# A change to a kernel

A Trainium2 kernel in raw Bass. Each change is traced through the code before it is run; then its result is given, and at the end why.

## The inputs

From the reference program:

~~~python
kernel_name = 'mk_sandwich_d1_jaxref_r4_866f90'
~~~

The reference program's inputs, by name, type and shape:

~~~text
L0_attn_hidden_states: float32 [8, 512, 512]
L0_attn_q_w: float32 [512, 512]
L0_attn_q_b: float32 [512]
L0_attn_k_w: float32 [32, 512]
L0_attn_k_b: float32 [32]
L0_attn_v_w: float32 [32, 512]
L0_attn_v_b: float32 [32]
L0_attn_o_w: float32 [512, 512]
L0_attn_o_b: float32 [512]
L0_ffn_router_weight: float32 [8, 512]
L0_ffn_gate_up_proj: float32 [8, 704, 512]
L0_ffn_down_proj: float32 [8, 512, 352]
L0_ffn_sh_gate_w: float32 [1408, 512]
L0_ffn_sh_up_w: float32 [1408, 512]
L0_ffn_sh_down_w: float32 [512, 1408]
L0_ffn_shared_gate_w: float32 [1, 512]
~~~

## The kernel

This version passes the check below. Parts that the changes do not touch are left out, as marked.

~~~python
import concourse.bass as bass
from concourse import mybir
from contextlib import ExitStack
F32 = mybir.dt.float32
F32R = mybir.dt.float32r
BF16 = mybir.dt.bfloat16
I32 = mybir.dt.int32
U32 = mybir.dt.uint32
ALU = mybir.AluOpType
ACT = mybir.ActivationFunctionType
AX_X = mybir.AxisListType.X
P = 128
S = 512
NB = 8
D = 512
C = D // P
QT = S // P
H = 16
HD = D // H
HG = P // HD
E = 8
# ... lines 22 to 27 left out
TS = 512
# ... lines 29 to 36 left out
        self.engine, self.sem, self.n = engine, sem, 0
# ... lines 38 to 41 left out
class InverseStd:
    STEPS = 4 * NEWTON + 1
# ... lines 44 to 51 left out
        self.bias = sb("bias" + name, [P, QT])
# ... lines 53 to 59 left out
    def await_stats(self, n, tiles=QT):
        self.nc.vector.wait_ge(self.row_six, QT * n + tiles)
    def aggregate(self, tiles=range(QT)):
        for i in tiles:
            last = self.nc.vector.bn_aggr(self.mean_var[:, i, :], self.stats[:, i, :])
        if tiles[-1] == QT - 1:
            last.then_inc(self.row_var, 1)
    def halve(self, n):
        self.nc.vector.wait_ge(self.row_var, 3 * n + 1)
        self.nc.vector.tensor_scalar(self.half[:], self.mean_var[:, :, 1], EPS, 0.5, ALU.add,
                                     ALU.mult).then_inc(self.row_var, 1)
    def shift_bits(self, n):
        self.nc.vector.wait_ge(self.row_var, 3 * n + 2)
        self.nc.vector.tensor_scalar(self.bits[:].bitcast(I32), self.half[:].bitcast(I32), 1, None,
                                     ALU.logical_shift_right).then_inc(self.row_var, 1)
    def guess(self, n):
        self.nc.vector.wait_ge(self.row_var, 3 * n + 3)
        self.nc.vector.tensor_scalar(self.t[:, 2, :].bitcast(I32), self.bits[:].bitcast(I32), -1.0, MAGIC,
                                     ALU.mult, ALU.add).then_inc(self.guessed, 1)
    def refine(self, n):
        zero, three_halves = self.constants[:, 0, :], self.constants[:, 1, :]
        a, b, y = self.t[:, 0, :], self.t[:, 1, :], self.t[:, 2, :]
        at = self.STEPS * n
        self.nc.gpsimd.wait_ge(self.guessed, n + 1)
        def step(out, in0, in1, op):
            nonlocal at
            at += 1
            self.nc.gpsimd.tensor_tensor(out, in0, in1, op).then_inc(self.newton, 1)
            self.nc.gpsimd.wait_ge(self.newton, at)
        for k in range(NEWTON):
            step(a, y, y, ALU.mult)
            step(b, a, self.half[:], ALU.mult)
            step(a, three_halves, b, ALU.subtract)
            y_next = self.rstd[:] if k == NEWTON - 1 else y
            step(y_next, y, a, ALU.mult)
        step(b, self.mean_var[:, :, 0], self.rstd[:], ALU.mult)
        self.nc.gpsimd.tensor_tensor(self.bias[:], zero, b, ALU.subtract).then_inc(self.ready, 1)
def build_attention(nc, x, wq, wvk, wo, wr, qb, vkb, ob, x1_out, xn_out, logits, idf, idb, mask, norm_constants):
    ctx = ExitStack()
    with ctx:
        def sb(name, shape, dt=F32):
            return ctx.enter_context(nc.sbuf_tensor("at_" + name, shape, dt))
        def sem(name):
            return ctx.enter_context(nc.semaphore("at_" + name))
        wq_s = [sb(f"wq{j}", [P, C, D], F32R) for j in range(2)]
        wvk_s = [sb(f"wvk{j}", [P, C, 2 * HD], F32R) for j in range(2)]
        wo_s = [sb(f"wo{j}", [P, C, D], F32R) for j in range(2)]
        wr_s = [sb(f"wr{j}", [P, C, R], F32R) for j in range(2)]
        qb_s = sb("qb", [P, C])
        vkb_s = sb("vkb", [2 * HD, 1])
        vks_s = sb("vks", [2 * HD, 1])
        vkbs_s = sb("vkbs", [2 * HD, 1])
        ob_s = sb("ob", [P, D])
        x_in = sb("x_in", [P, QT, D])
        x_res = sb("x_res", [P, QT, D])
        y = sb("y", [P, QT, D])
        xn2 = sb("xn2", [P, QT, D])
        xT = [sb(f"xT{j}", [P, C, S], F32R) for j in range(2)]
        vk = sb("vk", [2 * HD, S])
        vk_h = [sb(f"vk_h{j}", [2 * HD, S], F32R) for j in range(2)]
        q_h = [[sb(f"q_h{j}{r}", [P, S], F32R) for j in range(2)] for r in range(2)]
# ... lines 121 to 137 stand in the diff
        x_in_s, x_res_s = sem("x_in_s"), sem("x_res_s")
        q_moved = [sem(f"q_moved{c}") for c in range(C)]
        q_spilled = [sem(f"q_spilled{c}") for c in range(C)]
# ... lines 141 to 163 stand in the diff
            turn(0, True, False)
            with engine.Fori(1, NB - 1) as b:
                turn(b, False, False)
            turn(NB - 1, False, True)
        def seq(dram, b):
            return dram[bass.ds(b, 1)].rearrange("o p t d -> p (o t) d")
        @block.sync
        def _(sp):
            sp.dma_start(y[:], wq).then_inc(w_in, 16)
            sp.dma_start(xn2[:], wo).then_inc(w_in, 16)
            sp.dma_start(x_in[:], seq(x, 0)).then_inc(x_in_s, 16)
            sp.dma_start(x_res[:, :, 0:2 * HD], wvk).then_inc(w_in, 16)
            sp.dma_start(x_res[:, :, 2 * HD:2 * HD + R], wr).then_inc(w_in, 16)
            sp.dma_start(qb_s[:], qb).then_inc(b_in, 16)
            sp.dma_start(vkb_s[:], vkb).then_inc(b_in, 16)
            sp.dma_start(ob_s[:], ob.partition_broadcast(P)).then_inc(b_in, 16)
            def store_x1(n):
                sp.wait_ge(x1_ready, QT * n + QT)
                sp.dma_start(seq(x1_out, n), y[:]).then_inc(x1_stored, 16)
            def store_xn(n):
                sp.wait_ge(xn_ready, QT * n + QT)
                sp.dma_start(seq(xn_out, n), xn2[:]).then_inc(xn_stored, 16)
            def move_qkv(n):
                sp.wait_ge(qkv_lo, 5 * n + 1)
                for at, half in ((0, 0), (1, 0), (2, 1)):
                    sp.dma_start(Ks[HD * at:HD * at + HD, :].bitcast(F32),
                                 vk_h[half][HD:2 * HD, :].bitcast(F32)).then_inc(k_moved, 16)
                for c in range(C + 1):
                    if c < C:
                        sp.wait_ge(qkv_lo, 5 * n + 2 + c)
                        for half in range(2):
                            sp.dma_start(q_dram[half, c], q_h[c % 2][half][:].bitcast(F32)).then_inc(q_spilled[c], 16)
                    if c > 0:
                        sp.wait_ge(q_spilled[c - 1], 32 * n + 32)
                        for at, half in ((0, 0), (1, 1), (2, 0)):
                            sp.dma_start(Qs[HD * at:HD * at + HD, HG * (c - 1):HG * c, :].bitcast(F32),
                                         q_dram[half, c - 1].rearrange("(g d) t -> d g t", g=HG)
                                         ).then_inc(q_moved[c - 1], 16)
            move_qkv(0)
            sp.wait_ge(w_split, 4)
            sp.dma_start(x_res[:], seq(x, 0)).then_inc(x_res_s, 16)
            def turn(b, first, last):
                if not last:
                    sp.wait_ge(xT1_ps, C * b + C)
                    sp.dma_start(x_in[:], seq(x, b + 1)).then_inc(x_in_s, 16)
                if not first:
# ... lines 210 to 219 stand in the diff
            sp.wait_ge(x1_stored, 16 * NB)
            sp.wait_ge(xn_stored, 16 * NB)
        @block.tensor
        def _(pe):
            def split_product(out, w, x_, cols, xcols):
                n = 0
                for c in range(C):
                    for i, j in PASSES:
                        last = nc.tensor.matmul(out, w[i][:, c, cols], x_[j][:, c, xcols],
                                                start=(n == 0), stop=(n == 3 * C - 1))
                        n += 1
                return last
            def transpose_x(src, c, out, done):
                for t in range(QT):
                    last = nc.tensor.transpose(out[:, t * P:(t + 1) * P], src[:, t, c * P:(c + 1) * P], idf[:])
                last.then_inc(done, 1)
            def project_qkv(n, u, start=False):
                if u == 0:
# ... lines 238 to 249 stand in the diff
                pe.wait_ge(qkv_lo, 5 * n + 1)
                for j in range(QT):
# ... lines 252 to 267 stand in the diff
                pe.wait_ge(lgT_ready, n + 1)
                for t in range(QT):
                    last = nc.tensor.matmul(S_ps[2][:, t * R:(t + 1) * R], lgT[:, t * P:(t + 1) * P],
                                            idf[0:R, 0:R], start=True, stop=True)
                last.then_inc(lg_ps, 1)
            def turn(b, first, last):
                for s in range(H + 3):
                    if s < H:
                        if s == 0:
                            pe.wait_ge(k_moved, 48 * b + 48)
                            pe.wait_ge(v_ready, b + 1)
                            if not first:
# ... lines 280 to 313 stand in the diff
                    if s == H + 1 and not last:
                        for u in (2, 3, 4):
                            project_qkv(b + 1, u)
# ... lines 317 to 340 stand in the diff
                    pe.wait_ge(OT_lo, C * b + c + 1)
                    if c == 0 and not last:
# ... lines 343 to 359 stand in the diff
            dve.wait_ge(b_in, 48)
            nc.vector.memset(vks_s[HD:2 * HD, :], SCALE)
            nc.vector.memset(vks_s[0:HD, :], 1.0).then_inc(w_split, 1)
            dve.wait_ge(w_split, 1)
            nc.vector.tensor_tensor(vkbs_s[:], vkb_s[:], vks_s[:], ALU.mult).then_inc(w_split, 1)
            def whole_norm(k, n, src, ready):
                for i in range(QT):
                    dve.wait_ge(ready, QT * n + i + 1)
                    norm[k].row_stats(src, i)
                norm[k].await_stats(n)
                norm[k].aggregate()
                norm[k].halve(n)
                norm[k].shift_bits(n)
                norm[k].guess(n)
            def low_x(n, c, ps, hi_sem, lo_sem):
                dve.wait_ge(hi_sem, C * n + c + 1)
                nc.vector.tensor_tensor(xT[1][:, c, :], ps[:], xT[0][:, c, :].bitcast(F32),
                                        ALU.subtract).then_inc(lo_sem, 1)
            def low_qkv(n, u):
                dve.wait_ge(qkv_hi, 5 * n + u + 1)
                if u == 0:
                    nc.vector.tensor_copy(vk_h[0][:], vk[:]).then_inc(halved, 1)
                    dve.wait_ge(halved, n + 2)
                    nc.vector.tensor_tensor(vk_h[1][:], vk[:], vk_h[0][:].bitcast(F32),
# ... lines 384 to 390 stand in the diff
                dve.wait_ge(v_ps, n + 1)
                nc.vector.tensor_copy(V[:], T_ps[0][:, 0:QT * HD].rearrange("p (t d) -> p t d", t=QT)).then_inc(v_ready, 1)
            dve.wait_ge(x_in_s, 16)
            for i in range(QT):
                norm[0].row_stats(x_in, i)
            norm[0].await_stats(0)
            norm[0].aggregate()
            norm[0].halve(0)
            norm[0].shift_bits(0)
            norm[0].guess(0)
            dve.wait_ge(w_in, 64)
            for src, dst in ((y[:], wq_s), (xn2[:], wo_s), (x_res[:, :, 0:2 * HD], wvk_s),
                             (x_res[:, :, 2 * HD:2 * HD + R], wr_s)):
                last = nc.vector.tensor_copy(dst[0][:], src)
            last.then_inc(halved, 1)
            dve.wait_ge(halved, 1)
            for src, dst in ((y[:], wq_s), (xn2[:], wo_s), (x_res[:, :, 0:2 * HD], wvk_s),
                             (x_res[:, :, 2 * HD:2 * HD + R], wr_s)):
# ... lines 409 to 415 stand in the diff
            def take_projection(n):
                dve.wait_ge(x1_stored, 16 * n)
                dve.wait_ge(xn_ready, QT * n)
                dve.wait_ge(projected, QT * n + QT)
                for i in range(QT):
                    last = nc.vector.tensor_tensor(y[:, i, :], O_ps[i][:], ob_s[:], ALU.add)
                    last.then_inc(y_ready, 1)
            def take_logits(n):
# ... lines 424 to 502 stand in the diff
            def normalize(dst, src, k, n, i, done):
                act.wait_ge(norm[k].ready, n + 1)
                nc.scalar.activation(dst[:, i, :], src[:, i, :], ACT.Identity, bias=norm[k].bias[:, i:i + 1],
                                     scale=norm[k].rstd[:, i:i + 1]).then_inc(done, 1)
            def high_x(n, c, ps, ps_sem, hi_sem):
                act.wait_ge(ps_sem, C * n + c + 1)
                nc.scalar.activation(xT[0][:, c, :], ps[:], ACT.Copy).then_inc(hi_sem, 1)
            def high_qkv(n, u, start=False):
                act.wait_ge(qkv_ps, 5 * n + u + 1)
                if u == 0:
                    if start:
                        act.wait_ge(w_split, 2)
                    else:
                        act.wait_ge(k_moved, 48 * n)
                    nc.scalar.activation(vk[:], S_ps[0][0:2 * HD, :], ACT.Identity, bias=vkbs_s[:],
                                         scale=vks_s[:]).then_inc(qkv_hi, 1)
                else:
                    if u > 2:
# ... lines 521 to 557 stand in the diff
                            act.wait_ge(mixed, C * b + g - 1)
# ... lines 559 to 602 stand in the diff
                normalize(y, y, 1, NB - 1, i, y_normed)
            act.wait_ge(xn_stored, 16 * NB - 16)
# ... lines 605 to 630 stand in the diff
    with ctx:
        def sb(name, shape, dt=F32):
            return ctx.enter_context(nc.sbuf_tensor("ro_" + name, shape, dt))
        def sem(name):
            return ctx.enter_context(nc.semaphore("ro_" + name))
        first_place = sb("first_place", [P, E])
        slots_before = sb("slots_before", [P, E])
# ... lines 638 to 641 left out
        before = sb("before", [P, P], BF16)
        ones = sb("ones", [P, P], BF16)
# ... lines 644 to 652 left out
        tiles = [sb(f"tiles{k}", [P, E]) for k in range(2)]
# ... lines 654 to 664 left out
        constants, shifted, exponentials = sem("constants"), sem("shifted"), sem("exponentials")
# ... lines 666 to 674 left out
        def _(pool):
# ... lines 676 to 686 left out
        def _(act):
# ... lines 688 to 691 left out
        def _(pe):
# ... lines 693 to 703 left out
        def _(dve):
            steps = Steps(dve, own)
            dve.wait_ge(constants, 2)
            scores = logits[:, :, 0:E]
# ... lines 708 to 715 left out
            for k in range(2):
                src = prob if k == 0 else t2
# ... lines 718 to 782 left out
        self.nc, self.pe, self.rows, self.xT, self.act = nc, pe, rows, xT, act
# ... lines 784 to 810 left out
    def transpose_x(self, src, c, idf):
        ps = self.gate_up_ps[1 - c // 2][c % 2]
        for t in range(QT):
            last = self.nc.tensor.transpose(ps[:, t * P:(t + 1) * P], src[:, t, c * P:(c + 1) * P], idf[:])
        last.then_inc(self.s["xT_done"], 1)
def high_x(nc, n, c, xT, gate_up_ps, s):
    nc.scalar.wait_ge(s["xT_done"], C * n + c + 1)
    nc.scalar.activation(xT[0][:, c, :], gate_up_ps[1 - c // 2][c % 2][:], ACT.Copy).then_inc(s["xT_hi"], 1)
def low_x(nc, n, c, xT, gate_up_ps, s):
    nc.vector.wait_ge(s["xT_hi"], C * n + c + 1)
    nc.vector.tensor_tensor(xT[1][:, c, :], gate_up_ps[1 - c // 2][c % 2][:], xT[0][:, c, :].bitcast(F32),
                            ALU.subtract).then_inc(s["xT_lo"], 1)
# ... lines 823 to 843 left out
def build_experts(nc, xn, gu, dn, ys, token_of_slot, tile_expert, idf):
    ctx = ExitStack()
    with ctx:
        def sb(name, shape, dt=F32):
            return ctx.enter_context(nc.sbuf_tensor("ex_" + name, shape, dt))
        def sem(name):
            return ctx.enter_context(nc.semaphore("ex_" + name))
# ... lines 851 to 857 left out
        index = [sb(f"index{r}", [P, QT], U32) for r in range(2)]
        xT = [sb(f"xT{j}", [P, C, TS], F32R) for j in range(2)]
# ... lines 860 to 862 left out
        bank = [ctx.enter_context(nc.psum_tensor(f"ex_bank{i}", [P, 512], F32)) for i in range(8)]
# ... lines 864 to 871 left out
        def piece(which, k, src, halves, j=None):
# ... lines 873 to 882 left out
        def _(sp):
# ... lines 884 to 901 left out
        def _(pool):
# ... lines 903 to 920 left out
        def _(pe):
# ... lines 922 to 960 left out
        def _(act):
# ... lines 962 to 984 left out
        def _(dve):
# ... lines 986 to 1001 left out
def build_shared(nc, xn, shg, shu, shd, ys, x1, out, gate, weight, slot, idf, norm_constants):
    ctx = ExitStack()
    with ctx:
        def sb(name, shape, dt=F32):
            return ctx.enter_context(nc.sbuf_tensor("sh_" + name, shape, dt))
        def sem(name):
            return ctx.enter_context(nc.semaphore("sh_" + name))
# ... lines 1009 to 1013 left out
        x_in = sb("x_in", [P, QT, D])
        xT = [sb(f"xT{j}", [P, C, TS], F32R) for j in range(2)]
# ... lines 1016 to 1019 left out
        index = sb("index", [P, 2, QT], U32)
        scales = sb("scales", [P, 3, QT])
        norm = InverseStd(nc, sb, sem, "", norm_constants)
        bank = [ctx.enter_context(nc.psum_tensor(f"sh_bank{i}", [P, 512], F32)) for i in range(8)]
# ... lines 1024 to 1026 left out
        x_in_s, x1_in, stored = sem("x_in_s"), sem("x1_in"), sem("stored")
# ... lines 1028 to 1039 left out
        def _(sp):
# ... lines 1041 to 1061 left out
        def _(pe):
# ... lines 1063 to 1090 left out
        def _(act):
# ... lines 1092 to 1102 left out
            def normalize(b):
                for i in range(QT):
                    act.wait_ge(norm.ready, b + 1)
                    nc.scalar.activation(f[:, i, :], f[:, i, :], ACT.Identity, bias=norm.bias[:, i:i + 1],
                                         scale=norm.rstd[:, i:i + 1]).then_inc(normed, 1)
            def turn(b, last, begun=0):
# ... lines 1109 to 1117 left out
                for i in range(QT):
                    act.wait_ge(s["out_done"], QT * b + i + 1)
                    nc.scalar.activation(f[:, i, :], out_ps[i][:], ACT.Copy,
                                         scale=scales[:, 2, i:i + 1]).then_inc(s["out_taken"], 1)
# ... lines 1122 to 1127 left out
        def _(dve):
# ... lines 1129 to 1171 left out
        def _(pool):
# ... lines 1173 to 1188 left out
def build_constants(nc, idf, idb, mask, norm_constants):
    with nc.semaphore("made") as made, nc.Block() as block:
        @block.gpsimd
        def _(pool):
# ... lines 1193 to 1204 left out
def build_layer(nc, x, wq, wvk, wo, wr, qb, vkb, ob, gu, dn, shg, shu, shd, out):
# ... lines 1206 to 1210 left out
    with ExitStack() as ctx:
        def sb(name, shape, dt=F32):
            return ctx.enter_context(nc.sbuf_tensor(name, shape, dt))
        idf, idb, mask = sb("idf", [P, P]), sb("idb", [P, P], BF16), sb("mask", [P, P], BF16)
# ... lines 1215 to 1256 left out
~~~

## The check

Each version is built for the chip and then run in the instruction-level simulator with its race detector on. The run must end, and the outputs must be finite and agree with the reference within bounds. A version can fail by a data race, a semaphore race, a deadlock, NaN or inf, wrong values, a read of memory that it has not written, or a refusal by the build. The simulator fills memory that was never written with NaN and refuses most reads of bytes that still belong to an earlier tile. The race detector takes semaphore waits and drains, with what follows from them, as order. Queue order serves between TensorE's matmuls and transposes, except in the row-tile case below; on another engine it does not order a compute instruction's write after an earlier compute instruction's read, whatever the distance. It also counts as data races, when nothing orders them, two engines on one PSUM bank and 32-partition quadrant, reads included; two matmuls from different row tiles of one tiling mode into one bank and quadrant; and two Pool instructions in which different Q7 cores both read or both write the same 16 partitions, the cores being counted from each operand's start partition. A wait on an engine's compute instruction covers its earlier compute instructions. Most reads of SBUF or PSUM bytes last written under another tensor's name are refused, padding included.

## Change 1, to the kernel above

~~~diff
--- before.py
+++ after.py
@@ -121,17 +121,21 @@
         Qs = sb("Qs", [3 * HD, H, S], F32R)
         Ks = sb("Ks", [3 * HD, S], F32R)
         V = sb("V", [P, QT, HD])
+        ones_f = sb("ones_f", [P, QT, HD])
         PW = QT * (QT + 1) // 2 * P
-        Pb = [sb(f"P{r}", [P, PW]) for r in range(3)]
+        minus_max = [sb(f"minus_max{r}", [P, QT, P], F32R) for r in range(3)]
         PT = [sb(f"PT{r}", [P, HG, PW]) for r in range(2)]
         OT = [sb(f"OT{j}", [P, C, S], F32R) for j in range(2)]
         nmax = sb("nmax", [P, 3, QT])
-        rsum = sb("rsum", [P, 3, QT])
-        rinv = sb("rinv", [P, 3, QT])
+        over_sum = sb("over_sum", [P, S])
+        mixed_f = sb("mixed_f", [P, S])
+        ones = sb("ones", [P, P], F32R)
         norm = [InverseStd(nc, sb, sem, f"_{of}", norm_constants) for of in ("x", "projection", "x1")]
         lgT = y[0:R, 0, :]
         bank = [ctx.enter_context(nc.psum_tensor(f"at_bank{i}", [P, 512], F32)) for i in range(8)]
-        S_ps, T_ps, A_ps = bank[0:4], bank[4:7], bank[7]
+        S_ps, T_ps = bank[0:3], bank[4:7]
+        sum_ps, A_ps = bank[3], bank[7]
+        X_ps = bank[0:4]
         O_ps = [bank[4], bank[5], bank[6], bank[7]]
         w_in, w_split = sem("w_in"), sem("w_split")
         b_in = sem("b_in")
@@ -141,23 +145,22 @@
         k_moved = sem("k_moved")
         q_dram = nc.dram_tensor("q_dram", (2, C, P, S), F32, kind="Internal").ap()
         x1_stored, xn_stored = sem("x1_stored"), sem("xn_stored")
-        scores, transposed, mixed, projected = sem("scores"), sem("transposed"), sem("mixed"), sem("projected")
+        scores, shifted, mixed, projected = sem("scores"), sem("shifted"), sem("mixed"), sem("projected")
         xT1_ps, qkv_ps, v_ps, xT2_ps = sem("xT1_ps"), sem("qkv_ps"), sem("v_ps"), sem("xT2_ps")
         rt_ps, lg_ps = sem("rt_ps"), sem("lg_ps")
-        halved, inverted = sem("halved"), sem("inverted")
-        max_ready, p_scaled, xT1_lo, xT2_lo, OT_lo = (sem("max_ready"), sem("p_scaled"), sem("xT1_lo"),
-                                                      sem("xT2_lo"), sem("OT_lo"))
+        halved, inverted, mixed_taken = sem("halved"), sem("inverted"), sem("mixed_taken")
+        max_ready, xT1_lo, xT2_lo, OT_lo = sem("max_ready"), sem("xT1_lo"), sem("xT2_lo"), sem("OT_lo")
         qkv_lo, v_ready, y_ready, lg_ready = sem("qkv_lo"), sem("v_ready"), sem("y_ready"), sem("lg_ready")
-        p_ready, pt_ready, xT1_hi, xT2_hi, OT_hi = (sem("p_ready"), sem("pt_ready"), sem("xT1_hi"),
-                                                    sem("xT2_hi"), sem("OT_hi"))
+        pt_ready, xT1_hi, xT2_hi, OT_hi = sem("pt_ready"), sem("xT1_hi"), sem("xT2_hi"), sem("OT_hi")
         qkv_hi, x_normed, y_normed, xn_ready, lgT_ready = (sem("qkv_hi"), sem("x_normed"), sem("y_normed"),
                                                            sem("xn_ready"), sem("lgT_ready"))
-        x1_ready = sem("x1_ready")
-        POFF = [i * (i + 1) // 2 * P for i in range(QT)]
-        TBANK = [(0, 0), (1, 0), (2, 0), (1, (QT - 1) * P)]
+        x1_ready, diagonal_ready, ones_ready = sem("x1_ready"), sem("diagonal_ready"), sem("ones_ready")
+        S_UNITS = [((2, 0), (0, (QT - 1) * P)), ((3, 0),), ((1, 0),)]
+        T_UNITS = [((0, 0),), ((1, 0), (3, (QT - 1) * P)), ((2, 0),)]
         TOFF = [0, QT * P, 2 * QT * P, (2 * QT - 1) * P]
+        TFROM = [0, QT * P, 2 * QT * P]
         TW = [QT * P, QT * P, 2 * P]
-        TFROM = [0, QT * P, 2 * QT * P]
+        UNIT_PS = [S_ps[0], S_ps[1], S_ps[2], S_ps[0], S_ps[1]]
         AV_STEP = [HG * g + HG + 2 for g in range(C)]
         block = ctx.enter_context(nc.Block())
         def turns(engine, turn):
@@ -210,10 +213,11 @@
                     sp.wait_ge(x1_ready, QT * b)
                     sp.dma_start(x_res[:], seq(x, b)).then_inc(x_res_s, 16)
                     store_x1(b - 1)
+                if not last:
+                    sp.wait_ge(shifted, 3 * H * b + 3 * H)
+                    move_qkv(b + 1)
+                if not first:
                     store_xn(b - 1)
-                if not last:
-                    sp.wait_ge(scores, H * QT * b + H * QT)
-                    move_qkv(b + 1)
             turns(sp, turn)
             store_x1(NB - 1)
             store_xn(NB - 1)
@@ -238,12 +242,12 @@
                     pe.wait_ge(xT1_lo, C * n + C)
                     if start:
                         pe.wait_ge(w_split, 4)
-                if u == 4:
-                    pe.wait_ge(qkv_lo, 5 * n + 1)
+                if u >= 3:
+                    pe.wait_ge(qkv_lo, 5 * n + u - 2)
                 if u == 0:
                     last = split_product(S_ps[0][0:2 * HD, :], wvk_s, xT, slice(0, 2 * HD), slice(0, S))
                 else:
-                    last = split_product(S_ps[u % 4][:], wq_s, xT, slice((u - 1) * P, u * P), slice(0, S))
+                    last = split_product(UNIT_PS[u][:], wq_s, xT, slice((u - 1) * P, u * P), slice(0, S))
                 last.then_inc(qkv_ps, 1)
             def transpose_v(n):
                 pe.wait_ge(pt_ready, 3 * H * n)
@@ -252,16 +256,17 @@
                     last = nc.tensor.matmul(T_ps[0][:, j * HD:(j + 1) * HD], vk[0:HD, j * P:(j + 1) * P],
                                             idf[0:HD, 0:HD], start=True, stop=True)
                 last.then_inc(v_ps, 1)
+            pe.wait_ge(ones_ready, 2)
             pe.wait_ge(x_normed, QT)
             for c in range(C):
-                transpose_x(x_in, c, S_ps[c], xT1_ps)
+                transpose_x(x_in, c, X_ps[c], xT1_ps)
             for u in range(5):
                 project_qkv(0, u, True)
             transpose_v(0)
-            def transpose_xn(n):
+            def transpose_xn(n, chunks):
                 pe.wait_ge(xn_ready, QT * n + QT)
-                for c in range(C):
-                    transpose_x(xn2, c, S_ps[c], xT2_ps)
+                for c in chunks:
+                    transpose_x(xn2, c, X_ps[c], xT2_ps)
             def route(n):
                 pe.wait_ge(xT2_lo, C * n + C)
                 split_product(S_ps[0][0:R, :], wr_s, xT, slice(0, R), slice(0, S)).then_inc(rt_ps, 1)
@@ -280,34 +285,39 @@
                                 pe.wait_ge(lg_ready, b - 1)
                         if s % HG == 0:
                             pe.wait_ge(q_moved[s // HG], 48 * b + 48)
-                        for i in range(QT):
+                        for u, tiles in enumerate(S_UNITS):
                             if s > 0:
-                                pe.wait_ge(p_ready, H * QT * b + QT * (s - 1) + i + 1)
-                            n = (i + 1) * P
-                            nc.tensor.matmul(S_ps[i][:, 0:n], Qs[:, s, i * P:(i + 1) * P], Ks[:, 0:n],
-                                             start=True, stop=False)
-                            nc.tensor.matmul(S_ps[i][:, i * P:n], idb[:], mask[:],
-                                             start=False, stop=True).then_inc(scores, 1)
+                                pe.wait_ge(max_ready, 3 * H * b + 3 * (s - 1) + u + 1)
+                            for i, col in tiles:
+                                n = (i + 1) * P
+                                nc.tensor.matmul(S_ps[u][:, col:col + n], Qs[:, s, i * P:(i + 1) * P], Ks[:, 0:n],
+                                                 start=True, stop=False)
+                                lastt = nc.tensor.matmul(S_ps[u][:, col + i * P:col + n], idb[:], mask[:],
+                                                         start=False, stop=True)
+                            lastt.then_inc(scores, 1)
                     if s == H and not last:
                         pe.wait_ge(x_normed, QT * b + 2 * QT)
-                        pe.wait_ge(p_ready, H * QT * b + H * QT)
+                        pe.wait_ge(max_ready, 3 * H * b + 3 * H)
+                        pe.wait_ge(mixed_taken, C * b + C - 1)
                         for c in range(C):
-                            transpose_x(x_in, c, S_ps[c], xT1_ps)
+                            transpose_x(x_in, c, X_ps[c], xT1_ps)
                     if 2 <= s < H + 2:
                         h = s - 2
-                        pe.wait_ge(p_scaled, H * b + h + 1)
-                        for tb, tiles in ((0, (0,)), (1, (1, 3)), (2, (2,))):
+                        pe.wait_ge(diagonal_ready, H * b + h + 1)
+                        for tb, tiles in enumerate(T_UNITS):
                             if h > 0:
                                 pe.wait_ge(pt_ready, 3 * H * b + 3 * (h - 1) + tb + 1)
                             elif not first:
                                 pe.wait_ge(y_ready, QT * b)
-                            for j in tiles:
-                                for i in range(j, QT):
-                                    col = TBANK[j][1] + (i - j) * P
-                                    src = POFF[i] + j * P
-                                    lastt = nc.tensor.transpose(T_ps[tb][:, col:col + P],
-                                                                Pb[h % 3][:, src:src + P], idf[:])
-                            lastt.then_inc(transposed, 1)
+                            for j, col in tiles:
+                                n = (QT - j) * P
+                                nc.tensor.matmul(T_ps[tb][:, col:col + n], Ks[:, j * P:(j + 1) * P], Qs[:, h, j * P:S],
+                                                 start=True, stop=False)
+                                nc.tensor.matmul(T_ps[tb][:, col:col + P], mask[:], idb[:], start=False, stop=False)
+                                lastt = nc.tensor.matmul(T_ps[tb][:, col:col + n], ones[:],
+                                                         minus_max[h % 3][:, j:QT, :].rearrange("p i k -> p (i k)"),
+                                                         start=False, stop=True)
+                            lastt.then_inc(shifted, 1)
                     if s == H and not last:
                         project_qkv(b + 1, 0)
                         project_qkv(b + 1, 1)
@@ -317,24 +327,20 @@
                     if s in AV_STEP:
                         g = AV_STEP.index(s)
                         pe.wait_ge(pt_ready, 3 * H * b + 3 * HG * (g + 1))
-                        if not first:
-                            if g == 0:
-                                pe.wait_ge(y_ready, QT * b)
                         if g > 0:
-                            pe.wait_ge(OT_lo, C * b + g)
-                        for j in range(QT):
-                            for k in range(HG):
-                                lastt = nc.tensor.matmul(
-                                    A_ps[HD * k:HD * k + HD, j * P:S], V[:, j, :],
-                                    PT[g % 2][:, k, TOFF[j]:TOFF[j] + (QT - j) * P],
-                                    start=(j == 0), stop=(j == QT - 1), tile_position=(0, HD * k))
+                            pe.wait_ge(mixed_taken, C * b + g)
+                        for weights, out in ((V, A_ps), (ones_f, sum_ps)):
+                            for j in range(QT):
+                                for k in range(HG):
+                                    lastt = nc.tensor.matmul(
+                                        out[HD * k:HD * k + HD, j * P:S], weights[:, j, :],
+                                        PT[g % 2][:, k, TOFF[j]:TOFF[j] + (QT - j) * P],
+                                        start=(j == 0), stop=(j == QT - 1), tile_position=(0, HD * k))
                         lastt.then_inc(mixed, 1)
                 if not first:
                     if not last:
                         pe.wait_ge(qkv_lo, 5 * b + 10)
-                    else:
-                        pe.wait_ge(p_ready, H * QT * b + H * QT)
-                    transpose_xn(b - 1)
+                    transpose_xn(b - 1, range(C - 1))
                 if not last:
                     transpose_v(b + 1)
                 for c in range(C):
@@ -343,17 +349,18 @@
                         pe.wait_ge(v_ready, b + 2)
                     for i in range(QT):
                         if c == 0 and i == QT - 1:
-                            pe.wait_ge(OT_lo, C * b + C)
+                            pe.wait_ge(mixed_taken, C * b + C)
                         for n, (j, k) in enumerate(PASSES):
                             lastt = nc.tensor.matmul(O_ps[i][:], OT[j][:, c, i * P:(i + 1) * P], wo_s[k][:, c, :],
                                                      start=(c == 0 and n == 0), stop=(c == C - 1 and n == 2))
                         if c == C - 1:
                             lastt.then_inc(projected, 1)
                 if not first:
+                    transpose_xn(b - 1, [C - 1])
                     route(b - 1)
             turns(pe, turn)
             pe.wait_ge(lg_ready, NB - 1)
-            transpose_xn(NB - 1)
+            transpose_xn(NB - 1, range(C))
             route(NB - 1)
         @block.vector
         def _(dve):
@@ -384,7 +391,7 @@
                                             ALU.subtract).then_inc(qkv_lo, 1)
                 else:
                     r = (u - 1) % 2
-                    nc.vector.scalar_tensor_tensor(out=q_h[r][1][:], in0=S_ps[u % 4][:], scalar=qb_s[:, u - 1:u],
+                    nc.vector.scalar_tensor_tensor(out=q_h[r][1][:], in0=UNIT_PS[u][:], scalar=qb_s[:, u - 1:u],
                                                    in1=q_h[r][0][:].bitcast(F32), op0=ALU.add,
                                                    op1=ALU.subtract).then_inc(qkv_lo, 1)
             def take_v(n):
@@ -409,7 +416,7 @@
                 last = nc.vector.tensor_tensor(dst[1][:], src, dst[0][:].bitcast(F32), ALU.subtract)
             last.then_inc(w_split, 2)
             for c in range(C):
-                low_x(0, c, S_ps[c], xT1_hi, xT1_lo)
+                low_x(0, c, X_ps[c], xT1_hi, xT1_lo)
             for u in range(5):
                 low_qkv(0, u)
             take_v(0)
@@ -424,79 +431,74 @@
                 dve.wait_ge(lg_ps, n + 1)
                 nc.vector.tensor_copy(logits[:, bass.ds(QT * n, QT), :],
                                       S_ps[2][:, 0:QT * R].rearrange("p (t r) -> p t r", t=QT)).then_inc(lg_ready, 1)
+            def scale_mixed(n, g):
+                dve.wait_ge(mixed, C * n + g + 1)
+                nc.vector.reciprocal(over_sum[:], sum_ps[:]).then_inc(inverted, 1)
+                dve.wait_ge(inverted, C * n + g + 1)
+                nc.vector.tensor_tensor(mixed_f[:], A_ps[:], over_sum[:], ALU.mult).then_inc(mixed_taken, 1)
             def low_mixed(n, g):
                 dve.wait_ge(OT_hi, C * n + g + 1)
-                nc.vector.tensor_tensor(OT[1][:, g, :], A_ps[:], OT[0][:, g, :].bitcast(F32),
+                nc.vector.tensor_tensor(OT[1][:, g, :], mixed_f[:], OT[0][:, g, :].bitcast(F32),
                                         ALU.subtract).then_inc(OT_lo, 1)
-            def invert(n, h):
-                dve.wait_ge(p_ready, H * QT * n + QT * h + QT)
-                nc.vector.reciprocal(rinv[:, h % 3, :], rsum[:, h % 3, :]).then_inc(inverted, 1)
             def turn(b, first, last):
                 if not first:
                     take_projection(b - 1)
-                for s in range(H + 1):
-                    norms = []
-                    if not first:
-                        norms += [(1, b - 1, y, y_ready, 0), (2, b - 1, y, x1_ready, 8)]
-                    if not last:
-                        norms.append((0, b + 1, x_in, x_in_s, 4))
-                    if s < H:
-                        ending = [(k, n) for k, n, _, _, at in norms if s == at + QT]
-                        for i in range(QT):
-                            if i == 0:
-                                for k, n in ending:
-                                    norm[k].await_stats(n)
-                            dve.wait_ge(scores, H * QT * b + QT * s + i + 1)
-                            nc.vector.tensor_reduce(nmax[:, s % 3, i:i + 1], S_ps[i][:, 0:(i + 1) * P], AX_X,
-                                                    ALU.max, negate=True).then_inc(max_ready, 1)
-                            if i == 1 and s >= 1:
-                                invert(b, s - 1)
+                norms = []
+                if not first:
+                    norms += [(1, b - 1, y, y_ready, 0), (2, b - 1, y, x1_ready, 10)]
+                if not last:
+                    norms.append((0, b + 1, x_in, x_in_s, 4))
+                for s in range(H):
+                    ending = [(k, n) for k, n, _, _, at in norms if s == at + QT]
+                    for u, tiles in enumerate(S_UNITS):
+                        if u == 0:
                             for k, n in ending:
-                                if i == 0:
-                                    norm[k].aggregate()
-                                elif i == 1:
-                                    norm[k].halve(n)
-                                elif i == 2:
-                                    norm[k].shift_bits(n)
-                                else:
-                                    norm[k].guess(n)
-                    if s >= 1:
-                        h = s - 1
-                        if s == H:
-                            invert(b, h)
-                        dve.wait_ge(inverted, H * b + h + 1)
-                        for i in range(QT):
-                            o = POFF[i]
-                            last_ = nc.vector.tensor_scalar(Pb[h % 3][:, o:o + (i + 1) * P],
-                                                            Pb[h % 3][:, o:o + (i + 1) * P],
-                                                            rinv[:, h % 3, i:i + 1], None, ALU.mult)
-                        last_.then_inc(p_scaled, 1)
+                                norm[k].await_stats(n)
+                            if s >= 3:
+                                dve.wait_ge(diagonal_ready, H * b + s - 2)
+                            elif not first:
+                                dve.wait_ge(diagonal_ready, H * b)
+                        dve.wait_ge(scores, 3 * H * b + 3 * s + u + 1)
+                        for i, col in tiles:
+                            last_ = nc.vector.tensor_reduce(nmax[:, s % 3, i:i + 1], S_ps[u][:, col:col + (i + 1) * P],
+                                                            AX_X, ALU.max, negate=True)
+                        last_.then_inc(max_ready, 1)
+                        for k, n in ending:
+                            (norm[k].aggregate, lambda: norm[k].halve(n), lambda: norm[k].shift_bits(n))[u]()
                     for k, n, src, ready, at in norms:
                         if at <= s < at + QT:
                             i = s - at
                             dve.wait_ge(ready, 16 * n + 16 if k == 0 else QT * n + i + 1)
                             norm[k].row_stats(src, i)
-                    if s - 1 in AV_STEP[:3]:
-                        low_mixed(b, AV_STEP.index(s - 1))
+                    for k, n in ending:
+                        norm[k].guess(n)
+                    if s - 1 in AV_STEP:
+                        scale_mixed(b, AV_STEP.index(s - 1))
+                    if s - 2 in AV_STEP:
+                        low_mixed(b, AV_STEP.index(s - 2))
+                if AV_STEP[C - 2] == H - 2:
+                    low_mixed(b, C - 2)
                 if not last:
                     for c in range(C):
-                        low_x(b + 1, c, S_ps[c], xT1_hi, xT1_lo)
+                        low_x(b + 1, c, X_ps[c], xT1_hi, xT1_lo)
                     for u in range(5):
                         low_qkv(b + 1, u)
-                low_mixed(b, 3)
+                scale_mixed(b, C - 1)
+                low_mixed(b, C - 1)
                 if not first:
-                    for c in range(C):
-                        low_x(b - 1, c, S_ps[c], xT2_hi, xT2_lo)
+                    for c in range(C - 1):
+                        low_x(b - 1, c, X_ps[c], xT2_hi, xT2_lo)
                 if not last:
                     take_v(b + 1)
                 if not first:
+                    low_x(b - 1, C - 1, X_ps[C - 1], xT2_hi, xT2_lo)
                     take_logits(b - 1)
             turns(dve, turn)
             take_projection(NB - 1)
             whole_norm(1, NB - 1, y, y_ready)
             whole_norm(2, NB - 1, y, x1_ready)
             for c in range(C):
-                low_x(NB - 1, c, S_ps[c], xT2_hi, xT2_lo)
+                low_x(NB - 1, c, X_ps[c], xT2_hi, xT2_lo)
             take_logits(NB - 1)
         @block.scalar
         def _(act):
@@ -521,37 +523,26 @@
                         act.wait_ge(q_spilled[u - 3], 32 * n + 32)
                     elif not start:
                         act.wait_ge(q_spilled[u + 1], 32 * n)
-                    nc.scalar.activation(q_h[(u - 1) % 2][0][:], S_ps[u % 4][:], ACT.Identity,
+                    nc.scalar.activation(q_h[(u - 1) % 2][0][:], UNIT_PS[u][:], ACT.Identity,
                                          bias=qb_s[:, u - 1:u]).then_inc(qkv_hi, 1)
             for i in range(QT):
                 normalize(x_in, x_in, 0, 0, i, x_normed)
             for c in range(C):
-                high_x(0, c, S_ps[c], xT1_ps, xT1_hi)
+                high_x(0, c, X_ps[c], xT1_ps, xT1_hi)
             for u in range(5):
                 high_qkv(0, u, True)
             def high_mixed(n, g, start=False):
-                act.wait_ge(mixed, C * n + g + 1)
+                act.wait_ge(mixed_taken, C * n + g + 1)
                 if g == 0 and not start:
                     act.wait_ge(projected, QT * n)
-                nc.scalar.activation(OT[0][:, g, :], A_ps[:], ACT.Copy).then_inc(OT_hi, 1)
+                nc.scalar.activation(OT[0][:, g, :], mixed_f[:], ACT.Copy).then_inc(OT_hi, 1)
             def take_lgT(n):
                 act.wait_ge(rt_ps, n + 1)
                 act.wait_ge(x1_stored, 16 * n + 16)
                 nc.scalar.activation(lgT, S_ps[0][0:R, :], ACT.Copy).then_inc(lgT_ready, 1)
             def turn(b, first, last):
-                def exp(s, i):
-                    act.wait_ge(max_ready, H * QT * b + QT * s + i + 1)
-                    if i == 0:
-                        if s >= 3:
-                            act.wait_ge(transposed, 3 * H * b + 3 * (s - 2))
-                        elif not first:
-                            act.wait_ge(transposed, 3 * H * b)
-                    o = POFF[i]
-                    nc.scalar.activation(Pb[s % 3][:, o:o + (i + 1) * P], S_ps[i][:, 0:(i + 1) * P], ACT.Exp,
-                                         bias=nmax[:, s % 3, i:i + 1], scale=1.0,
-                                         accum_out=rsum[:, s % 3, i:i + 1]).then_inc(p_ready, 1)
-                def copy_pt(h, tb):
-                    act.wait_ge(transposed, 3 * H * b + 3 * h + tb + 1)
+                def exp(h, tb):
+                    act.wait_ge(shifted, 3 * H * b + 3 * h + tb + 1)
                     g = h // HG
                     if h % HG == 0 and tb == 0:
                         if g >= 2:
@@ -559,44 +550,34 @@
                         elif not first:
                             act.wait_ge(mixed, C * b)
                     nc.scalar.activation(PT[g % 2][:, h % HG, TFROM[tb]:TFROM[tb] + TW[tb]],
-                                         T_ps[tb][:, 0:TW[tb]], ACT.Copy).then_inc(pt_ready, 1)
-                for s in range(H + 2):
-                    if s < H:
-                        exp(s, 0)
-                        exp(s, 1)
-                    if s - 1 in AV_STEP[:3]:
-                        high_mixed(b, AV_STEP.index(s - 1), first)
+                                         T_ps[tb][:, 0:TW[tb]], ACT.Exp).then_inc(pt_ready, 1)
+                for s in range(2, H + 2):
+                    if s - 2 in AV_STEP:
+                        high_mixed(b, AV_STEP.index(s - 2), first)
                     if s == H and not last:
                         for c in range(C):
-                            high_x(b + 1, c, S_ps[c], xT1_ps, xT1_hi)
-                    if s >= 2:
-                        copy_pt(s - 2, 0)
-                    if s < H:
-                        exp(s, 2)
-                    if s >= 2:
-                        copy_pt(s - 2, 1)
-                    if s < H:
-                        exp(s, 3)
-                    if s >= 2:
-                        copy_pt(s - 2, 2)
+                            high_x(b + 1, c, X_ps[c], xT1_ps, xT1_hi)
+                    for tb in range(3):
+                        exp(s - 2, tb)
                     for i in (0, 1) if s % 2 == 0 else (2, 3):
-                        if s in (6, 7) and not first:
+                        if s in (8, 9) and not first:
                             normalize(y, y, 1, b - 1, i, y_normed)
-                        if s in (10, 11) and not last:
+                        if s in (12, 13) and not last:
                             normalize(x_in, x_in, 0, b + 1, i, x_normed)
-                        if s in (14, 15) and not first:
-                            act.wait_ge(xn_stored, 16 * b - 16)
-                            normalize(xn2, y, 2, b - 1, i, xn_ready)
                     if s == H and not last:
                         high_qkv(b + 1, 0)
                         high_qkv(b + 1, 1)
                 if not last:
                     for u in (2, 3, 4):
                         high_qkv(b + 1, u)
-                high_mixed(b, 3)
+                if not first:
+                    act.wait_ge(xn_stored, 16 * b - 16)
+                    for i in range(QT):
+                        normalize(xn2, y, 2, b - 1, i, xn_ready)
+                high_mixed(b, C - 1)
                 if not first:
                     for c in range(C):
-                        high_x(b - 1, c, S_ps[c], xT2_ps, xT2_hi)
+                        high_x(b - 1, c, X_ps[c], xT2_ps, xT2_hi)
                     take_lgT(b - 1)
             turns(act, turn)
             for i in range(QT):
@@ -605,26 +586,40 @@
             for i in range(QT):
                 normalize(xn2, y, 2, NB - 1, i, xn_ready)
             for c in range(C):
-                high_x(NB - 1, c, S_ps[c], xT2_ps, xT2_hi)
+                high_x(NB - 1, c, X_ps[c], xT2_ps, xT2_hi)
             take_lgT(NB - 1)
         @block.gpsimd
         def _(pool):
-            def add_residual(n):
-                norm[1].refine(n)
+            def add_residual(n, i):
                 pool.wait_ge(x_res_s, 16 * n + 16)
-                for i in range(QT):
-                    pool.wait_ge(y_normed, QT * n + i + 1)
-                    nc.gpsimd.tensor_tensor(y[:, i, :], y[:, i, :], x_res[:, i, :], ALU.add).then_inc(x1_ready, 1)
+                pool.wait_ge(y_normed, QT * n + i + 1)
+                nc.gpsimd.tensor_tensor(y[:, i, :], y[:, i, :], x_res[:, i, :], ALU.add).then_inc(x1_ready, 1)
+            nc.gpsimd.memset(ones_f[:], 1.0).then_inc(ones_ready, 1)
+            pool.wait_ge(ones_ready, 1)
+            nc.gpsimd.tensor_copy(ones[:], ones_f[:].rearrange("p t d -> p (t d)")).then_inc(ones_ready, 1)
             def turn(b, first, last):
-                if not first:
-                    add_residual(b - 1)
-                if not last:
-                    norm[0].refine(b + 1)
+                for h in range(H):
+                    pool.wait_ge(max_ready, 3 * H * b + 3 * h + 3)
+                    if h >= 3:
+                        pool.wait_ge(shifted, 3 * H * b + 3 * (h - 2))
+                    elif not first:
+                        pool.wait_ge(shifted, 3 * H * b)
+                    nc.gpsimd.tensor_tensor(minus_max[h % 3][:], idf[:].unsqueeze(1).to_broadcast([P, QT, P]),
+                                            nmax[:, h % 3, :].unsqueeze(2).to_broadcast([P, QT, P]),
+                                            ALU.mult).then_inc(diagonal_ready, 1)
+                    if h == 5 and not first:
+                        norm[1].refine(b - 1)
+                    if h == 8 and not last:
+                        norm[0].refine(b + 1)
+                    if 8 <= h < 8 + QT and not first:
+                        add_residual(b - 1, h - 8)
                 if not first:
                     norm[2].refine(b - 1)
             norm[0].refine(0)
             turns(pool, turn)
-            add_residual(NB - 1)
+            norm[1].refine(NB - 1)
+            for i in range(QT):
+                add_residual(NB - 1, i)
             norm[2].refine(NB - 1)
 def build_routing(nc, logits, gate, weight, slot, token_of_slot, tile_expert, idx_hi=None):
     ctx = ExitStack()
~~~

### Trace

1. The diff, in order.
- Buffers: `Pb`, `rsum`, `rinv` go. `ones_f`, `minus_max` (3), `over_sum`, `mixed_f`, `ones` come. `S_ps` becomes banks 0-2, `sum_ps` bank 3, `X_ps` banks 0-3.
- Semaphores: `transposed`, `p_scaled`, `p_ready` go. `shifted`, `mixed_taken`, `diagonal_ready`, `ones_ready` come. New unit tables.
- SP: `move_qkv` waits on `shifted`; `store_xn` comes after it.
- PE: projections use `UNIT_PS`; scores in 3 units; a second, transposed score product with mask and `-max`; AV also sums into `sum_ps`; the last `xn2` chunk is transposed after projection.
- DVE: reductions per unit, `scale_mixed`, norms rescheduled.
- ACT: Exp on the transposed scores, `mixed_f` to `OT`, `xn2` normalized later.
- Pool: ones, diagonals, residual pieces spread over heads.

2. Space per partition. Removed: 3·1280·4 + 96 = 15456 bytes. Added: 512 + 3·2048 + 2048 + 2048 + 512 = 11264. The total shrinks.

3. Algebra. `minus_max[q,i,k] = idf[q,k]*nmax[q,i]`, so `ones` transposed times it gives `nmax[k,i]` on every key row: minus the maximum of query i·128+k. Slice `j:QT` has (4-j)·128 columns, matching `n`. The row product adds `idb.T @ mask = mask`; the transposed one adds `mask.T @ idb`, the transpose, in the diagonal block `col:col+P`. Rounding of `nmax` to F32R shifts numerator and sum alike.

4. Layout. T unit 1 holds j=1 in columns 0-383 and j=3 in 384-511; `TFROM[1]=512` puts j=3 at 896, which is `TOFF[3]=(2*4-1)*128`. Unit 2 starts at 1024 and ends at 1280 = `PW`. S unit 0 holds tile 2 (0-383) and tile 0 (384-511). Does the second `start=True` in such a bank hurt the first group? The Trainium skill's PSUM page says it clears bits over the bank but not data; the first group is already finished, so nothing is lost. In `sum_ps` and `A_ps` each k has its own quadrant, and j=0 covers all 512 columns.

5. Operands. `ones_f` and PT are both F32; `ones` and `minus_max` both F32R; mask and idb both BF16. Pool touches SBUF only (`idf`, `nmax`), all from partition 0, so its cores keep their own partitions. `scale_mixed` has one PSUM input per instruction. `ones` is written after `pool.wait_ge(ones_ready, 1)` and PE waits for 2 before anything else.

6. `nmax` and `minus_max` rings. At s=3 DVE waits `diagonal_ready` 16b+1, head 0 read; at s=0..2 later turns wait 16b. Pool at h=3 waits `shifted` 48b+3, head 0 consumed; h=0..2 wait 48b. Pool reads after `max_ready` 48b+3h+3. The rings hold.

7. Banks 0-2 at PE s=0. In turn b+1, is the read of u=4 (bank 1) or u=3 (bank 0) finished? `q_moved[0]` alone covers only `qkv_lo` 5n+3. The wait `v_ready` b+1 at s=0 covers `take_v`, which DVE issues after all `low_qkv`; a wait on an engine's compute instruction covers its earlier compute instructions. Route's banks: `lg_ready` is waited at s=0. Within projections, u=3 waits 5n+1 (u=0, bank 0) and u=4 waits 5n+2 (u=1, bank 1).

8. Bank 3. x transposes at s=16 wait `mixed_taken` 4b+3, so g=2's sum is read. AV g=3 at s=18 follows `xT1_lo` waited in `project_qkv`. AV g=0 of the next turn follows `route`, which waits `xT2_lo` 4n+4. The moved fourth `xn2` chunk follows the projection's `mixed_taken` 4b+4.

9. Bank 7 lost its `y_ready` wait at g=0. T's h=0 still waits `y_ready` QT*b earlier on PE, so O_ps[3] has been taken. Banks 4-6 have the same wait, and later `pt_ready` per unit. In the last turn, where `transpose_xn` lost its explicit wait, PE has already passed `diagonal_ready` for head 15, which Pool issues after `max_ready` 48b+48.

10. `mixed_f`, same-engine hazard: DVE writes g while `low_mixed(g-1)` read it on DVE, and PE no longer waits `OT_lo` between groups. For g=1, the max of s=9 follows `low_mixed(0)`; PE's s=10 scores wait on it and DVE waits on those before s=11. The tight case is the last turn: `low_mixed(7,2)` then `scale_mixed(7,3)`. There the reciprocal follows `low_mixed`, and `dve.wait_ge(inverted, C * n + g + 1)` waits on that reciprocal, covering the earlier read. ACT's read is covered by `OT_hi` in `low_mixed`. `over_sum`: PE's AV g > 0 waits `mixed_taken` 4b+g, and g=0 of a later turn follows the previous projection's wait for `mixed_taken` 4b; then `mixed` reaches DVE. Ordered.

11. Qs and Ks are now read until T of h=15. SP waits `shifted` 48b+48 before moving. Cycle? PE issues T15 at s=17 before u=2,3,4. T15 needs `pt_ready` of head 14, which ACT gives at s=16 before `high_qkv(0)`. ACT's u=3 needs `q_spilled[0]`, from SP after `shifted` and `qkv_lo` 5n+2. No cycle.

12. s=16 handshake: `mixed_taken` 4b+3 comes at the end of DVE s=15 (AV at 14). DVE then waits `OT_hi` for g=2, issued by ACT at s=16 before `high_x`, after exp(13), which PE produced at s=15. `AV_STEP[2]==14==H-2` supplies the otherwise missing `low_mixed(b,2)`.

13. Norms. k=1: rows s=0-3, guess at the end of s=4, refine after Pool h=5, ACT normalizes at s=8,9, residuals at h=8-11. k=2: rows at s=10-13; s=10 needs residual 0 from h=8. Its guess is at s=14; refine ends Pool's turn. Pool's h=10 residual 2 needs ACT s=9 after exp(7), whose diagonal was issued at h=7. No cycle. k=0 guesses at s=8, refined after h=8, normalized at s=12,13. The lambdas are called at once, so k and n are current.

14. xn path. ACT waits `xn_stored` 16b-16, stored by SP in turn b-1, then normalizes before `high_mixed(b,3)`. PE transposes chunks 0-2, DVE's `low_x` 0-2 precede `take_v`, and `v_ready` releases projection. Chunk 3 comes after projection; DVE reads it after `take_v`, and ACT's `high_x` c=3 is behind only `high_mixed(b,3)`. Is ACT's `lgT` write over y ordered after its own read of y? `rt_ps` descends from `xn_ready`, so yes. `sp` reaches `store_xn` after `move_qkv`, which does not need xn.

15. PT reuse: g≥2 waits `mixed` 4b+g-1, and `mixed` is attached to the last ones matmul, after the V ones. The V rewrite by `take_v` waits `v_ps`, after AV g=3 in PE order. The tail: `norm[1].refine(7)`, residuals, `norm[2].refine(7)` match DVE's `whole_norm` order.

16. No fault was found. The riskiest new access is the `mixed_f` rewrite in the last turn, closed by the wait on `inverted`; next is bank 3, closed by `mixed_taken` and `xT1_lo`. The remaining risk is a builder rule on the new broadcast or F32R operands. The forecast is a pass.

Verdict before the run: it passes the check (chance of passing: 85 in 100).

### Result

The version passed the check.

## Why change 1 passed

A near version deadlocked:

~~~text
DeadlockException: Deadlock detected!
simulate(): machine quiescent with 7 timeline(s) still parked — deadlock:
  Core 0: ACT waits for SP, SP waits for ACT.
  The program has branches, so an instruction said to be still to come may never run.
  Core 0: ACT is stuck at I-4097 (Activation, kernel.py:525): at_q_spilled0 (Sem125) is 64 and must be >= 96. SP I-211 (DMACopy, kernel.py:198) would add 16, but comes 7 instructions after I-194, where SP is stuck; 1 more instruction would add to it.
[cut]
~~~

From that version to this one:

~~~diff
--- before.py
+++ after.py
@@ -214,8 +214,9 @@
                     sp.dma_start(x_res[:], seq(x, b)).then_inc(x_res_s, 16)
                     store_x1(b - 1)
-                    store_xn(b - 1)
                 if not last:
                     sp.wait_ge(shifted, 3 * H * b + 3 * H)
                     move_qkv(b + 1)
+                if not first:
+                    store_xn(b - 1)
             turns(sp, turn)
             store_x1(NB - 1)
~~~

The easiest place to break is the order of the two jobs SP does late in a turn. ACT now normalizes `xn2` only after the loop `for u in (2, 3, 4): high_qkv(b + 1, u)`, and u=3 waits on `q_spilled[u - 3]`, that is `q_spilled[0]`, for `32 * n + 32`. Only SP's `move_qkv(n)` adds to that semaphore. `store_xn(b - 1)` waits on `xn_ready`, which ACT raises later in the same turn.

The passing version issues `move_qkv(b + 1)` first and `store_xn(b - 1)` after it. `move_qkv` waits on nothing that needs `xn_ready` of that turn, so ACT gets its spills, then normalizes, then SP stores. ACT's own `act.wait_ge(xn_stored, 16 * b - 16)` needs only the store SP made one turn earlier.

The near version stored first. ACT parked with `at_q_spilled0` at 64, needing 96: that is n=2, b=1, the first turn with both jobs. SP's next spill into it stood 7 instructions after I-194, where SP was stuck. The message does not print what I-194 waits for; it is likely the `xn_ready` wait in `store_xn`. Each engine then waited for the other. The rule comes from the code: each engine takes its instructions in order, so a wait parks everything behind it. The chip itself: not run.

The trace in hindsight. The forecast was right. Steps 11 and 14 decide it: step 11 puts ACT's u=3 behind `q_spilled[0]`, and step 14 says SP reaches `store_xn` "after `move_qkv`, which does not need xn". Step 16 ranked the `mixed_f` rewrite riskiest; the near run shows the SP order breaking instead.

Step 14 is false in "behind only `high_mixed(b,3)`": `high_x` for chunk 3 also follows `high_x` for chunks 0 to 2. The conclusion stands.

Step 8's "follows `route`" holds only from turn 2 on; turn 0 has no route, so turn 1 is covered by the `mixed_taken` wait in turn 0's projection.

The pass settles step 16's doubt about a builder rule on the broadcast and F32R operands. `build_constants` lies partly in left-out lines.

To carry over. When work on one engine is moved later in a turn, recheck every queue that waits for its result: a store of that result must not stand ahead of a move that the producing engine needs before it reaches that work.
